# A change to a kernel

A Trainium2 kernel in raw Bass. Each change is traced through the code before it is run; then its result is given, and at the end why.

## The inputs

From the reference program:

~~~python
kernel_name = 'mk_prb_d1_jaxref_r4_50d9b7'
_drawn_inputs = setup_inputs
def setup_inputs(seed: int=0):
    np.random.seed(seed)
    _w = jnp.asarray
    def _L0_attn_setup():
        import jax, jax.numpy as jnp
        import numpy as np
        B, T, D = (8, 1024, 256)
        key = jax.random.key(seed)
        ks = jax.random.split(key, 7)
        s1 = 1.0 / np.sqrt(D)
        return {'x': jax.random.normal(ks[0], (B, T, D), dtype=jnp.float32), 'W1': jax.random.normal(ks[1], (D, D), dtype=jnp.float32) * s1, 'b1': jnp.zeros((D,), dtype=jnp.float32), 'w2': jax.random.normal(ks[2], (1, D), dtype=jnp.float32) * s1, 'b2': jnp.zeros((1,), dtype=jnp.float32), 'Wc': jax.random.normal(ks[3], (D, 2 * D), dtype=jnp.float32) * (1.0 / np.sqrt(2 * D)), 'bc': jnp.zeros((D,), dtype=jnp.float32)}
    _L0_attn_in = _L0_attn_setup()
    def _L0_ffn_setup():
        import jax, jax.numpy as jnp
        import numpy as np
        DIM = 256
        HIDDEN = 768
        SCALE = 1.0 / 127.0
        def _dequant(w_int, dtype):
            return w_int.astype(dtype) * jnp.asarray(SCALE, dtype)
        key = jax.random.key(seed)
        k_x, k_g, k_u, k_d = jax.random.split(key, 4)
        x = jax.random.normal(k_x, (4, 512, DIM), dtype=jnp.float32)
        w_gate = jax.random.randint(k_g, (HIDDEN, DIM), -127, 128, dtype=jnp.int32)
        w_up = jax.random.randint(k_u, (HIDDEN, DIM), -127, 128, dtype=jnp.int32)
        w_down = jax.random.randint(k_d, (DIM, HIDDEN), -127, 128, dtype=jnp.int32)
        return {'x': x, 'w_gate': w_gate, 'w_up': w_up, 'w_down': w_down}
    _L0_ffn_in = _L0_ffn_setup()
    _d = {'L0_attn_x': _L0_attn_in['x'], 'L0_attn_W1': _L0_attn_in['W1'], 'L0_attn_b1': _L0_attn_in['b1'], 'L0_attn_w2': _L0_attn_in['w2'], 'L0_attn_b2': _L0_attn_in['b2'], 'L0_attn_Wc': _L0_attn_in['Wc'], 'L0_attn_bc': _L0_attn_in['bc'], 'L0_ffn_w_gate': _L0_ffn_in['w_gate'], 'L0_ffn_w_up': _L0_ffn_in['w_up'], 'L0_ffn_w_down': _L0_ffn_in['w_down']}
    _x0 = _d['L0_attn_x']
    _d['L0_attn_x'] = jax.random.normal(jax.random.fold_in(jax.random.key(seed), 1), (2, 4096, 256), dtype=_x0.dtype)
    del _x0
    return _d
def setup_inputs(seed=0):
    import zlib
    import numpy as np
    out = dict(_drawn_inputs(seed))
    spreads = {'L0_attn_b1': (0.0, 0.1), 'L0_attn_bc': (0.0, 0.1)}
    factors = {}
    for name, (base, spread) in spreads.items():
        noise = np.random.default_rng([zlib.crc32(name.encode()), seed]).standard_normal(out[name].shape)
        drawn = base * np.exp(spread * noise) if base else spread * noise
        out[name] = jnp.asarray(drawn.astype(out[name].dtype))
    for name, factor in factors.items():
        out[name] = (out[name] * factor).astype(out[name].dtype)
    return out
~~~

## The kernel

This version passes the check below. Parts that the changes do not touch are left out, as marked.

~~~python
from contextlib import ExitStack
import numpy as np
import concourse.bass as bass
from concourse import mybir
F32 = mybir.dt.float32
F16 = mybir.dt.float16
BF16 = mybir.dt.bfloat16
I32 = mybir.dt.int32
ALU = mybir.AluOpType
ACT = mybir.ActivationFunctionType
AX = mybir.AxisListType
P = 128
SEQS, SEQ_LEN, D, HID = 2, 4096, 256, 768
TOKENS = SEQS * SEQ_LEN
BLK = 512
PAIR = 2 * P
NBLK = TOKENS // BLK
BLK_SEQ = SEQ_LEN // BLK
TILES = TOKENS // P
TILES_SEQ = SEQ_LEN // P
KD = D // P
KH = HID // P
EPS = 1e-5
INV127 = float(np.float32(1.0 / 127.0))
INT_LIMIT = 127.0
FLOAT_LIMIT = 8.0
X_UP = 1024.0
W_UP = 4096.0
H_UP = 0.5
BANKS = 8
STAT_GROUPS = [[0], [1, 2], [3, 4], [5, 6, 7, 8], list(range(9, NBLK))]
def plan_order():
    def ln(i):
        ahead = [[("La", i + 1, pr)] if i + 1 < NBLK else [] for pr in range(2)]
        return [("Lb", i, 0)] + ahead[0] + [("Lb", i, 1)] + ahead[1] + [("S", i, 0), ("S", i, 1)]
    def pool(i):
        before = [("C", i - 1, 0), ("C", i - 1, 1)] if i else []
        return [("N0", i), ("N", i, 0), ("N", i, 1)] + before + [("Nl", i, 0), ("Nl", i, 1)]
    def spread(into, what):
        mixed, n = [], 0
        for m, st in enumerate(into):
            mixed.append(st)
            while n < len(what) and (n + 1) * len(into) <= (m + 1) * len(what):
                mixed.append(what[n])
                n += 1
        return mixed + what[n:]
    def stats(g):
        return [("B", i) for i in STAT_GROUPS[g]] + [("T", g)]
    fill = {k: [] for k in range(NBLK)}
    for k in range(8):
        fill[k] = ln(2 * k + 1) + (ln(2 * k + 2) if k < 7 else [])
    fill[0] = spread(fill[0][:6], stats(2)) + fill[0][6:]
    fill[1] = spread(fill[1][:6], stats(3)) + fill[1][6:]
    fill[2] = spread(fill[2], [("B", i) for i in STAT_GROUPS[4][:4]])
    fill[3] = spread(fill[3][:6], [("B", i) for i in STAT_GROUPS[4][4:]] + [("T", 4)]) + fill[3][6:]
    for seq, k in ((0, BLK_SEQ // 2), (1, BLK_SEQ)):
        steps = [("M0", seq), ("M1", seq), ("M2", seq), ("M3", seq)]
        fill[k] = spread(fill[k], steps) if fill[k] else steps
    n = 0
    for k, count in enumerate(POOLS):
        for _ in range(count):
            fill[k] += pool(n)
            n += 1
    assert n == NBLK
    order = []
    for k in range(NBLK):
        rest = fill[k] + ([("C", k, 0), ("C", k, 1)] if k == NBLK - 1 else [])
        for j in range(KH):
            order.append(("G", k, j))
            if j == 0 and k:
                order.append(("Gf", k - 1))
            if j == 1 and k:
                order += [("D", k - 1, 0), ("D", k - 1, 1)]
            order += rest[len(rest) * j // KH:len(rest) * (j + 1) // KH]
    last = NBLK - 1
    return order[:-2] + [("Gf", last)] + order[-2:] + [("D", last, 0), ("D", last, 1)]
POOLS = [0] * 5 + [1, 1, 1, 1, 2, 1, 2, 1, 2, 2, 2]
ORDER = [("Wa", 0), ("Lb", 0, 0), ("La", 1, 0), ("Lb", 0, 1), ("La", 1, 1), ("Wb", 0), ("S", 0, 0), ("S", 0, 1)] \
    + plan_order()
def plan_banks():
    groups = []
    for st in ORDER:
        kind, i = st[0], st[1]
        if kind in ("Lb", "S", "D", "C", "M1", "M2", "M3"):
            groups.append(st)
        elif kind == "G":
            groups += [("Gg",) + st[1:], ("Gu",) + st[1:]]
        elif kind == "N0":
            groups += [("Ne", i), ("Nr", i)]
    return groups
GROUPS = plan_banks()
GROUP_NO = {g: n for n, g in enumerate(GROUPS)}
TANHS = [st for st in ORDER if st[0] in ("S", "C")]
TANH_NO = {g: n for n, g in enumerate(TANHS)}
def block_kernel(nc, x, w1, wc, wg, wu, wd, b1, bc, w2, b2, ident_in, tri_in, fold_in, out):
    with ExitStack() as ctx:
        def sb(name, shape, dt):
            return ctx.enter_context(nc.sbuf_tensor(name, shape, dt))
        def sem(name):
            return ctx.enter_context(nc.semaphore(name))
        bank = [ctx.enter_context(nc.psum_tensor(f"bank{n}", [P, BLK], F32)) for n in range(BANKS)]
# ... lines 102 to 105 left out
        n_int, n_w1, n_wc = KH * D, KD * D, 2 * KD * D
        wide = sb("wide", [P, 3 * n_int + n_w1 + n_wc], F32)
        wg32, wu32, wd32 = (wide[:, n * n_int:(n + 1) * n_int] for n in range(3))
        w1_32 = wide[:, 3 * n_int:3 * n_int + n_w1].rearrange("p (k n) -> p k n", k=KD)
        wc_32 = wide[:, 3 * n_int + n_w1:].rearrange("p (k n) -> p k n", k=2 * KD)
        narrow = sb("narrow", [P, 3 * n_int + 2 * (n_w1 + n_wc)], F16)
        wg16, wu16, wd16 = (narrow[:, n * n_int:(n + 1) * n_int] for n in range(3))
        w1_16 = narrow[:, 3 * n_int:3 * n_int + 2 * n_w1].rearrange("p (s k n) -> p s k n", s=2, k=KD)
        wc_16 = narrow[:, 3 * n_int + 2 * n_w1:].rearrange("p (s k n) -> p s k n", s=2, k=2 * KD)
        H_RING = 8
        h16 = wide[:, 0:H_RING * BLK].bitcast(F16).rearrange("p (s r t) -> p s r t", s=2, r=H_RING)
        h32 = wide[:, H_RING * BLK:(H_RING + 2) * BLK].rearrange("p (r t) -> p r t", r=2)
        H_RING_WIDE = 7
# ... lines 119 to 125 left out
        num = sb("num", [P, KD, BLK], F32)
# ... lines 127 to 129 left out
        ident = sb("ident", [P, P], F32)
        ident_b = sb("ident_b", [P, P], BF16)
        tri = sb("tri", [P, P], F32)
        ones = sb("ones", [P, P], F32)
        fold = sb("fold", [3 * TILES_SEQ, TILES_SEQ], BF16)
        w2b = sb("w2b", [P, D], F32)
        b2b = sb("b2b", [P, 1], F32)
        bias = sb("bias", [3 * 32, 2 * D], F32)
        bias_b = sb("bias_b", [3 * 32, 2 * D], BF16)
        ones_b = sb("ones_b", [3 * 32, P], BF16)
        junk = sb("junk", [P, D], F32)
        stats = sb("stats", [P, 4, 6], F32)
        mv = sb("mv", [P, TILES, 2], F32)
        rstd = sb("rstd", [P, TILES], F32)
        newton = sb("newton", [P, TILES], F32)
        eps = sb("eps", [P, 1], F32)
        spare = sb("spare", [P, len(STAT_GROUPS) + SEQS], F32)
        score = sb("score", [P, TILES], F32)
        ee = sb("ee", [P, TILES], F32)
        sm = sb("sm", [P, 8, TILES_SEQ + 1], F32)
# ... lines 150 to 152 left out
        guard = sb("guard", [P, 8], F32)
        flag = sb("flag", [1, 1], I32)
        s_x = [sem(f"s_x{i}") for i in range(NBLK)]
        s_w1, s_wc, s_wg, s_wu, s_wd, s_cst = map(sem, ("s_w1", "s_wc", "s_wg", "s_wu", "s_wd", "s_cst"))
        s_out = sem("s_out")
        v_set, v_ok, v_flag, v_bn, v_mv, v_rs, v_xn, v_xlo, v_s, v_h, v_hlo, v_d, v_num, v_ctx, v_clo, \
            v_y, v_m, v_w = map(sem, ("v_set", "v_ok", "v_flag", "v_bn", "v_mv", "v_rs", "v_xn", "v_xlo",
                                      "v_s", "v_h", "v_hlo", "v_d", "v_num", "v_ctx", "v_clo", "v_y",
                                      "v_m", "v_w"))
        a_sq, a_x, a_s, a_sg, a_h, a_er, a_c, a_y, a_e, a_w = map(
            sem, ("a_sq", "a_x", "a_s", "a_sg", "a_h", "a_er", "a_c", "a_y", "a_e", "a_w"))
        p_ok, p_x, p_s, p_g, p_u, p_d, p_y, p_er, p_m = map(
            sem, ("p_ok", "p_x", "p_s", "p_g", "p_u", "p_d", "p_y", "p_er", "p_m"))
        g_set, g_x, g_ex, g_w = map(sem, ("g_set", "g_x", "g_ex", "g_w"))
        N_CONST = 11
        M_STEPS = 14
        M_MAX, M_NEG, M_DEN, M_PARTS, M_T = 3, 4, 7, 13, 14
        RS_STEPS = 5
        G_SET = 8
        def half(t):
            return t.rearrange("p (a n) -> p a n", a=2)
        def tokens(i, pr):
            return slice(i * BLK + pr * PAIR, i * BLK + (pr + 1) * PAIR)
        block = ctx.enter_context(nc.Block())
        class Program:
            def __init__(self, wide_operands):
                self.wide = wide_operands
                if wide_operands:
                    self.passes = self.passes_int = [(0, 0)]
                    self.x_up = self.w_up = 1.0
                    self.silu_scale = self.up_scale = self.down_scale = 1.0
                    self.h_ring = H_RING_WIDE
                    self.weights_ready = {"Lb": [(g_set, G_SET)], "G": [(a_w, 1), (v_w, 1)], "D": [(g_w, 1)]}
                else:
                    self.passes, self.passes_int = [(0, 0), (1, 0), (0, 1)], [(0, 0), (1, 0)]
                    self.x_up, self.w_up = X_UP, W_UP
# ... lines 189 to 195 left out
            def xn(self, s, k, t):
                return xt32[:, k, t] if self.wide else xt16[:, s, k, t]
            def ctx(self, s, k, t):
                return c32[:, k, t] if self.wide else c16[:, s, k, t]
            def w1(self, s, k):
                return w1_32[:, k, :] if self.wide else w1_16[:, s, k, :]
            def wc(self, s, k):
                return wc_32[:, k, :] if self.wide else wc_16[:, s, k, :]
            def up(self, which, k, j):
                w = (wg32, wu32) if self.wide else (wg16, wu16)
                return w[which][:, k * HID + j * P:k * HID + (j + 1) * P]
            def down(self, k):
                return (wd32 if self.wide else wd16)[:, k * D:(k + 1) * D]
            def h(self, s, n, t):
                return hw[:, n % self.h_ring, t] if self.wide else h16[:, s, n % self.h_ring, t]
            def x_ready(self, i, pr):
                return (a_x if self.wide else v_xlo), 2 * i + pr + 1
            def h_ready(self, n):
                return (v_h if self.wide else v_hlo), n + 1
            def ctx_ready(self, i, k):
                return (a_c if self.wide else v_clo), KD * i + k + 1
# ... lines 217 to 240 left out
        def tanh_freed(st):
            return (v_s if st[0] == "S" else v_y), 2 * st[1] + st[2] + 1
        def bank_of(g):
            return bank[GROUP_NO[g] % BANKS]
        def token_rows(a, i, pr=None):
            lo, n = (i * BLK, BLK) if pr is None else (tokens(i, pr).start, PAIR)
            return a[lo:lo + n, :].rearrange("(t p) d -> p t d", p=P)
        @block.sync
        def _(sp):
            def load_x(i):
                sp.dma_start(xres[:, 4 * i:4 * i + 4, :], token_rows(x, i)).then_inc(s_x[i], 16)
            def halves(w):
                return w.rearrange("(k p) n -> p k n", p=P)
            load_x(0)
            sp.dma_start(w1_32, halves(w1)).then_inc(s_w1, 16)
            sp.dma_start(wc_32, halves(wc)).then_inc(s_wc, 16)
            sp.dma_start(half(wg32.bitcast(I32)), halves(wg)).then_inc(s_wg, 16)
            sp.dma_start(half(wu32.bitcast(I32)), halves(wu)).then_inc(s_wu, 16)
            load_x(1)
            load_x(2)
            sp.dma_start(wd32.bitcast(I32).rearrange("p (k n) -> p k n", k=KH), halves(wd)).then_inc(s_wd, 16)
            for i in range(3, NBLK):
                load_x(i)
            for i in range(NBLK):
                for pr in range(2):
                    sp.wait_ge(v_y if i < NBLK - 1 else v_d, 2 * i + pr + 1)
                    sp.dma_start(token_rows(out, i, pr),
                                 xres[:, 4 * i + 2 * pr:4 * i + 2 * pr + 2, :]).then_inc(s_out, 16)
            sp.wait_ge(s_out, 16 * 2 * NBLK)
        def tensor_program(pe, pg):
            def open_bank(g):
                n = GROUP_NO[g]
                if n >= BANKS:
                    pe.wait_ge(*pg.freed(GROUPS[n - BANKS]))
                return bank[n % BANKS]
            def add_bias(dst, which):
                cols = slice(which * D, (which + 1) * D)
                if pg.wide:
                    pe.matmul(dst, ones[0:1, :], bias[0:1, cols], start=True, stop=False)
                else:
                    pe.matmul(dst, ones_b[:, :], bias_b[:, cols], start=True, stop=False)
            def stage(st):
# ... lines 283 to 364 left out
                elif kind == "M3":
                    b = open_bank(st)
                    pe.wait_ge(v_m, M_STEPS * i + M_PARTS)
                    bb = b[:, :].bitcast(BF16)
                    for q in range(2):
# ... lines 370 to 373 left out
            for st in ORDER:
                if st[0] not in seen:
                    seen.add(st[0])
                    for s, count in pg.weights_ready.get(st[0], ()):
                        pe.wait_ge(s, count)
                stage(st)
        def scalar_root(act, g):
            act.wait_ge(v_mv, STAT_GROUPS[g][-1] + 1)
            t = slice(4 * STAT_GROUPS[g][0], 4 * STAT_GROUPS[g][-1] + 4)
            act.activation(rstd[:, t], mv[:, t, 1], ACT.Sqrt, bias=eps[:, 0:1]).then_inc(a_sq, 1)
            act.activation(spare[:, g:g + 1], eps[:, :], ACT.Silu)
        def scalar_program(act, pg):
            def h_hi(i, j):
                n = KH * i + j
                if n == 0:
                    act.wait_ge(v_w, 3)
                    act.wait_ge(g_w, 1)
                if n >= H_RING:
                    act.wait_ge(p_d, 2 * ((n - H_RING) // KH + 1))
                act.wait_ge(v_h, n + 1)
                act.activation(pg.h(0, n, slice(0, BLK)), h32[:, n % 2, :], ACT.Copy).then_inc(a_h, 1)
            def stage(st):
                kind, i = st[0], st[1]
                if kind == "Wa" and not pg.wide:
                    act.activation(w1_16[:, 0, :, :], w1_32, ACT.Copy, scale=W_UP).then_inc(a_w, 1)
                elif kind == "Wb" and pg.wide:
                    act.activation(wg32, wg32.bitcast(I32), ACT.Copy, scale=INV127).then_inc(a_w, 1)
                elif kind == "Wb":
                    act.activation(wg16, wg32.bitcast(I32), ACT.Copy).then_inc(a_w, 1)
                    act.activation(wc_16[:, 0, :, :], wc_32, ACT.Copy, scale=W_UP).then_inc(a_w, 1)
                elif kind == "T":
                    scalar_root(act, i)
                elif kind == "Lb":
                    pr = st[2]
                    act.wait_ge(p_x, 2 * i + pr + 1)
                    dst = xt32[:, :, tokens(i, pr)] if pg.wide else xt16[:, 0, :, tokens(i, pr)]
                    act.activation(dst, half(bank_of(st)[:, :]), ACT.Copy, scale=pg.x_up).then_inc(a_x, 1)
                elif kind in ("S", "C"):
                    pr, n = st[2], TANH_NO[st]
                    if n >= 2:
                        act.wait_ge(*tanh_freed(TANHS[n - 2]))
                    act.wait_ge(p_s if kind == "S" else p_y, 2 * i + pr + 1)
                    act.activation(th[:, n % 2, :], bank_of(st)[:, :], ACT.Tanh, scale=pg.tanh_scale) \
                        .then_inc(a_s if kind == "S" else a_y, 1)
                elif kind == "G":
                    j = st[2]
                    n = KH * i + j
                    if n >= 2:
                        act.wait_ge(v_h, n - 1)
                    act.wait_ge(p_g, n + 1)
                    act.activation(sg[:, n % 2, :], bank_of(("Gg", i, j))[:, :], ACT.Silu,
                                   scale=pg.silu_scale).then_inc(a_sg, 1)
                    if j and not pg.wide:
                        h_hi(i, j - 1)
                elif kind == "Gf" and not pg.wide:
                    h_hi(i, KH - 1)
                elif kind == "N0":
                    if i:
                        act.wait_ge(g_ex, KD * i)
                    act.wait_ge(p_er, 2 * i + 1)
                    act.activation(erow[:, :], bank_of(("Ne", i))[:, :], ACT.Copy).then_inc(a_er, 1)
                    if i:
                        act.wait_ge(v_ctx, KD * i)
                    act.wait_ge(p_er, 2 * i + 2)
                    act.activation(rrow[:, :], bank_of(("Nr", i))[:, :], ACT.Copy).then_inc(a_er, 1)
                elif kind == "Nl":
                    k = st[2]
                    if i:
                        act.wait_ge(p_y, 2 * i)
                    act.wait_ge(v_ctx, KD * i + k + 1)
                    act.activation(pg.ctx(0, k, slice(0, BLK)), ex[:, k, :], ACT.Copy).then_inc(a_c, 1)
                elif kind == "M1":
                    act.wait_ge(v_m, M_STEPS * i + M_NEG)
                    act.activation(ee[:, i * TILES_SEQ:(i + 1) * TILES_SEQ], sm[:, 0, 0:TILES_SEQ],
                                   ACT.Exp, bias=sm[:, 7, 1:2]).then_inc(a_e, 1)
                    c = len(STAT_GROUPS) + i
                    act.activation(spare[:, c:c + 1], eps[:, :], ACT.Silu)
            for st in ORDER:
                stage(st)
        def vector_stats(dve, i):
            dve.wait_ge(s_x[i], 16)
            if i:
                dve.wait_ge(v_mv, i)
            for t in range(4):
                ins = dve.bn_stats(stats[:, t, :], xres[:, 4 * i + t, :])
            ins.then_inc(v_bn, 1)
            dve.wait_ge(v_bn, i + 1)
            for t in range(4):
                ins = dve.bn_aggr(mv[:, 4 * i + t, :], stats[:, t, :])
            ins.then_inc(v_mv, 1)
        def vector_root(dve, g):
            tiles = [4 * i + t for i in STAT_GROUPS[g] for t in range(4)]
            t = slice(tiles[0], tiles[-1] + 1)
            n = [RS_STEPS * g]
            def step(ins):
                n[0] += 1
                ins.then_inc(v_rs, 1)
                dve.wait_ge(v_rs, n[0])
            dve.wait_ge(a_sq, g + 1)
            step(dve.reciprocal(rstd[:, t], rstd[:, t]))
            step(dve.scalar_tensor_tensor(out=newton[:, t], in0=mv[:, t, 1], scalar=EPS, in1=rstd[:, t],
                                          op0=ALU.add, op1=ALU.mult))
            step(dve.tensor_tensor(newton[:, t], newton[:, t], rstd[:, t], ALU.mult))
            step(dve.tensor_scalar(newton[:, t], newton[:, t], -0.5, 1.5, ALU.mult, ALU.add))
            step(dve.tensor_tensor(rstd[:, t], rstd[:, t], newton[:, t], ALU.mult))
        def vector_normalise(dve, i, pr):
            n = 2 * i + pr
            if n >= 2:
                dve.wait_ge(p_x, n - 1)
            for t in range(2):
                c = 4 * i + 2 * pr + t
                ins = dve.tensor_scalar(xnat[:, pr, t, :], xres[:, c, :], mv[:, c, 0:1], rstd[:, c:c + 1],
                                        ALU.subtract, ALU.mult)
            ins.then_inc(v_xn, 1)
        def vector_program(dve, pg):
            def h_lo(i, j):
                n = KH * i + j
                dve.wait_ge(a_h, n + 1)
                dve.tensor_tensor(pg.h(1, n, slice(0, BLK)), h32[:, n % 2, :], pg.h(0, n, slice(0, BLK)),
                                  ALU.subtract).then_inc(v_hlo, 1)
            def softmax_start(b):
                def step(ins, n):
                    ins.then_inc(v_m, 1)
                    dve.wait_ge(v_m, M_STEPS * b + n)
                dve.wait_ge(v_s, 2 * BLK_SEQ * (b + 1))
                if b:
                    dve.wait_ge(a_e, b)
                step(dve.tensor_scalar(sm[:, 0, 0:TILES_SEQ], score[:, b * TILES_SEQ:(b + 1) * TILES_SEQ],
                                       b2b[:, 0:1], None, ALU.add), 1)
                step(dve.tensor_reduce(sm[:, 7, 0:1], sm[:, 0, 0:TILES_SEQ], AX.X, ALU.max), 2)
                step(dve.tensor_copy(mxb[:, :], sm[:, 7, 0:1].to_broadcast([P, P])), 3)
            def softmax_max(b):
                dve.wait_ge(p_m, 3 * b + 1)
                dve.tensor_reduce(sm[:, 7, 1:2], bank_of(("M1", b))[:, 0:P], AX.X, ALU.max,
                                  negate=True).then_inc(v_m, 1)
            def softmax_sums(b):
                n = [M_STEPS * b + M_NEG]
                def step(ins):
                    n[0] += 1
                    ins.then_inc(v_m, 1)
                    dve.wait_ge(v_m, n[0])
                m = bank_of(("M2", b))
                before, den, r1, r2 = (sm[:, q, :] for q in range(1, 5))
# ... lines 517 to 537 left out
            def softmax_rows(b):
                dve.wait_ge(p_m, 3 * b + 3)
                m = bank_of(("M3", b))[:, :].bitcast(BF16)
                dve.tensor_copy(erT[:, b, :, :], half(m[0:3 * TILES_SEQ, 0:2 * P])).then_inc(v_m, 1)
            def stage(st):
                kind, i = st[0], st[1]
                if kind == "Wa" and not pg.wide:
                    dve.wait_ge(a_w, 1)
                    dve.scalar_tensor_tensor(out=w1_16[:, 1, :, :], in0=w1_32, scalar=W_UP,
                                             in1=w1_16[:, 0, :, :], op0=ALU.mult,
                                             op1=ALU.subtract).then_inc(v_w, 1)
                elif kind == "Wb" and pg.wide:
                    dve.tensor_scalar(wu32, wu32.bitcast(I32), INV127, None, ALU.mult).then_inc(v_w, 1)
                elif kind == "Wb":
                    dve.tensor_copy(wu16, wu32.bitcast(I32)).then_inc(v_w, 1)
                    dve.wait_ge(a_w, 3)
                    dve.scalar_tensor_tensor(out=wc_16[:, 1, :, :], in0=wc_32, scalar=W_UP,
                                             in1=wc_16[:, 0, :, :], op0=ALU.mult,
                                             op1=ALU.subtract).then_inc(v_w, 1)
                elif kind == "B":
                    vector_stats(dve, i)
                elif kind == "T":
                    vector_root(dve, i)
                elif kind == "La":
                    vector_normalise(dve, i, st[2])
                elif kind == "Lb" and not pg.wide:
                    pr = st[2]
                    dve.wait_ge(a_x, 2 * i + pr + 1)
                    dve.scalar_tensor_tensor(out=xt16[:, 1, :, tokens(i, pr)], in0=half(bank_of(st)[:, :]),
                                             scalar=X_UP, in1=xt16[:, 0, :, tokens(i, pr)],
                                             op0=ALU.mult, op1=ALU.subtract).then_inc(v_xlo, 1)
                elif kind == "S":
                    pr, n = st[2], TANH_NO[st]
                    dve.wait_ge(a_s, 2 * i + pr + 1)
                    for t in range(2):
                        c = 4 * i + 2 * pr + t
                        h = th[:, n % 2, t * D:(t + 1) * D]
                        ins = dve.tensor_tensor_reduce(h, h, w2b[:, :], 1.0, 0.0, ALU.mult, ALU.add,
                                                       score[:, c:c + 1])
                    ins.then_inc(v_s, 1)
                elif kind == "G":
                    j = st[2]
# ... lines 580 to 584 left out
                    else:
                        if n == 0:
                            dve.wait_ge(a_w, 3)
                            dve.wait_ge(g_w, 1)
                            dve.wait_ge(v_w, 3)
                        if n >= 2:
                            dve.wait_ge(v_hlo, n - 1)
# ... lines 592 to 643 left out
        def pool_program(pool, pg):
            if pg.wide:
                pool.tensor_scalar(wd32, wd32.bitcast(I32), INV127, 0.0, ALU.mult, ALU.add).then_inc(g_w, 1)
            else:
                pool.tensor_scalar(wd16, wd32.bitcast(I32), 1.0, 0.0, ALU.mult, ALU.add).then_inc(g_w, 1)
            for st in ORDER:
                if st[0] != "N":
                    continue
                _, i, k = st
                n = KD * i + k + 1
                tok = slice(i * BLK, (i + 1) * BLK)
                pool.wait_ge(*pg.x_ready(i, 1))
                if i:
                    pool.wait_ge(*pg.ctx_ready(i - 1, k))
                if pg.wide:
                    src = xt32[:, k, tok]
                else:
                    pool.tensor_tensor(ex[:, k, :], xt16[:, 0, k, tok], xt16[:, 1, k, tok],
                                       ALU.add).then_inc(g_x, 1)
                    pool.wait_ge(g_x, n)
                    src = ex[:, k, :]
                pool.wait_ge(a_er, 2 * i + 1)
                pool.tensor_tensor(ex[:, k, :], src, erow[:, :], ALU.mult).then_inc(g_ex, 1)
        def branch(eng, program, who):
            eng.wait_ge(v_flag, 1)
            narrow_ok = who.value_load(flag[0:1, 0:1], min_val=0, max_val=1)
            with who.If(narrow_ok == 1):
                program(eng, Program(False))
            with who.Else():
                program(eng, Program(True))
        def check_reduce(dve, n, w, axis):
            return dve.tensor_reduce(guard[:, n:n + 1], w, axis, ALU.max, apply_absolute_value=True)
        @block.scalar
        def _(act):
            act.dma_start(ident[:, :], ident_in).then_inc(s_cst, 16)
            act.wait_ge(v_set, 1)
            for r in range(3):
                for q, b in enumerate((b1, bc)):
                    act.dma_start(bias[32 * r:32 * r + 1, q * D:(q + 1) * D], b).then_inc(s_cst, 16)
            act.dma_start(b2b[:, :], b2.partition_broadcast(P)).then_inc(s_cst, 16)
            act.dma_start(w2b[:, :], w2.partition_broadcast(P)).then_inc(s_cst, 16)
            act.dma_start(fold[:, :], fold_in).then_inc(s_cst, 16)
            act.dma_start(tri[:, :], tri_in).then_inc(s_cst, 16)
            scalar_root(act, 0)
            scalar_root(act, 1)
            branch(act, scalar_program, nc.scalar)
        @block.tensor
        def _(pe):
            pe.wait_ge(v_ok, 1)
            pe.matmul(bank[BANKS - 1][:, 0:1], ones[:, :], guard[:, 6:7], start=True, stop=True).then_inc(p_ok, 1)
            branch(pe, tensor_program, nc.tensor)
        @block.gpsimd
        def _(pool):
            n = [0]
            def step(ins):
                n[0] += 1
                ins.then_inc(g_set, 1)
                pool.wait_ge(g_set, n[0])
            pool.wait_ge(s_cst, 16 * N_CONST)
            pool.tensor_copy(ident_b[:, :], ident[:, :])
            rest = ex[0:96, 0, :]
            step(pool.tensor_scalar(rest, bias[:, :], X_UP * W_UP, 0.0, ALU.mult, ALU.add))
            step(pool.tensor_scalar(bias_b[:, :], rest, 1.0, 0.0, ALU.mult, ALU.add))
            for row in (32, 64, 64):
                rows = slice(row, row + 32)
                step(pool.tensor_tensor(rest[rows, :], rest[rows, :], bias_b[rows, :], ALU.subtract))
                step(pool.tensor_scalar(bias_b[rows, :], rest[rows, :], 1.0, 0.0, ALU.mult, ALU.add))
            assert n[0] == G_SET
            branch(pool, pool_program, nc.gpsimd)
        @block.vector
        def _(dve):
            dve.memset(bias[:, :], 0.0)
            dve.memset(eps[:, :], EPS).then_inc(v_set, 1)
            dve.memset(ones_b[:, :], 1.0)
            dve.memset(ones[:, :], 1.0).then_inc(v_set, 1)
            n = [2]
            def step(ins):
                n[0] += 1
                ins.then_inc(v_set, 1)
                dve.wait_ge(v_set, n[0])
            vector_stats(dve, 0)
            vector_root(dve, 0)
            vector_normalise(dve, 0, 0)
            vector_normalise(dve, 0, 1)
            dve.wait_ge(s_w1, 16)
            check_reduce(dve, 0, w1_32, AX.XY)
            dve.wait_ge(s_wc, 16)
            check_reduce(dve, 1, wc_32, AX.XY)
            dve.wait_ge(s_wg, 16)
            check_reduce(dve, 2, wg32.bitcast(I32), AX.X)
            dve.wait_ge(s_wu, 16)
            check_reduce(dve, 3, wu32.bitcast(I32), AX.X)
            vector_stats(dve, 1)
            vector_stats(dve, 2)
            vector_root(dve, 1)
            dve.wait_ge(s_wd, 16)
            step(check_reduce(dve, 4, wd32.bitcast(I32), AX.X))
            step(dve.tensor_scalar(guard[:, 0:2], guard[:, 0:2], FLOAT_LIMIT, None, ALU.is_le))
            step(dve.tensor_scalar(guard[:, 2:5], guard[:, 2:5], INT_LIMIT, None, ALU.is_le))
            dve.tensor_reduce(guard[:, 6:7], guard[:, 0:5], AX.X, ALU.min).then_inc(v_ok, 1)
            dve.wait_ge(g_set, G_SET)
            dve.wait_ge(p_ok, 1)
            dve.tensor_scalar(flag[:, :], bank[BANKS - 1][0:1, 0:1], P - 0.5, None, ALU.is_gt).then_inc(v_flag, 1)
            branch(dve, vector_program, nc.vector)
def kernel(**inputs):
# ... lines 749 to 752 left out
    arrays = {
# ... lines 754 to 756 left out
        "wg": a["L0_ffn_w_gate"].T,
        "wu": a["L0_ffn_w_up"].T,
        "wd": a["L0_ffn_w_down"].T,
        "b1": a["L0_attn_b1"].reshape(1, D),
        "bc": a["L0_attn_bc"].reshape(1, D),
        "w2": a["L0_attn_w2"].reshape(D),
        "b2": a["L0_attn_b2"],
        "ident": np.eye(P, dtype=np.float32),
        "tri": np.triu(np.ones((P, P), np.float32)),
        "fold": (np.arange(rows)[:, None] % TILES_SEQ == np.arange(TILES_SEQ)[None, :])
# ... lines 767 to 770 left out
    args = [nc.dram_tensor("in_" + name, v.shape, mybir.dt.from_np(v.dtype), kind="ExternalInput").ap()
            for name, v in arrays.items()]
    out = nc.dram_tensor("out_y", (TOKENS, D), F32, kind="ExternalOutput").ap()
# ... lines 774 to 777 left out
~~~

## The check

Each version is built for the chip and then run in the instruction-level simulator with its race detector on. The run must end, and the outputs must be finite and agree with the reference within bounds. A version can fail by a data race, a semaphore race, a deadlock, NaN or inf, wrong values, a read of memory that it has not written, or a refusal by the build. The simulator fills memory that was never written with NaN and refuses most reads of bytes that still belong to an earlier tile.

## Change 1, to the kernel above

~~~diff
--- before.py
+++ after.py
@@ -28,7 +28,7 @@
 W_UP = 4096.0
 H_UP = 0.5
 BANKS = 8
-STAT_GROUPS = [[0], [1, 2], [3, 4], [5, 6, 7, 8], list(range(9, NBLK))]
+STAT_GROUPS = [[0], [1], [2], [3, 4], [5, 6], [7, 8], [9, 10], [11, 12], [13, 14, 15]]
 def plan_order():
     def ln(i):
         ahead = [[("La", i + 1, pr)] if i + 1 < NBLK else [] for pr in range(2)]
@@ -49,10 +49,8 @@
     fill = {k: [] for k in range(NBLK)}
     for k in range(8):
         fill[k] = ln(2 * k + 1) + (ln(2 * k + 2) if k < 7 else [])
-    fill[0] = spread(fill[0][:6], stats(2)) + fill[0][6:]
-    fill[1] = spread(fill[1][:6], stats(3)) + fill[1][6:]
-    fill[2] = spread(fill[2], [("B", i) for i in STAT_GROUPS[4][:4]])
-    fill[3] = spread(fill[3][:6], [("B", i) for i in STAT_GROUPS[4][4:]] + [("T", 4)]) + fill[3][6:]
+        if k + 3 < len(STAT_GROUPS):
+            fill[k] = spread(fill[k][:3], stats(k + 3)) + fill[k][3:]
     for seq, k in ((0, BLK_SEQ // 2), (1, BLK_SEQ)):
         steps = [("M0", seq), ("M1", seq), ("M2", seq), ("M3", seq)]
         fill[k] = spread(fill[k], steps) if fill[k] else steps
@@ -75,8 +73,8 @@
     last = NBLK - 1
     return order[:-2] + [("Gf", last)] + order[-2:] + [("D", last, 0), ("D", last, 1)]
 POOLS = [0] * 5 + [1, 1, 1, 1, 2, 1, 2, 1, 2, 2, 2]
-ORDER = [("Wa", 0), ("Lb", 0, 0), ("La", 1, 0), ("Lb", 0, 1), ("La", 1, 1), ("Wb", 0), ("S", 0, 0), ("S", 0, 1)] \
-    + plan_order()
+ORDER = [("T", 1), ("Wa", 0), ("Lb", 0, 0), ("Lb", 0, 1), ("La", 1, 0), ("La", 1, 1), ("Wb", 0), ("S", 0, 0),
+         ("S", 0, 1), ("B", 2), ("T", 2)] + plan_order()
 def plan_banks():
     groups = []
     for st in ORDER:
@@ -92,7 +90,7 @@
 GROUP_NO = {g: n for n, g in enumerate(GROUPS)}
 TANHS = [st for st in ORDER if st[0] in ("S", "C")]
 TANH_NO = {g: n for n, g in enumerate(TANHS)}
-def block_kernel(nc, x, w1, wc, wg, wu, wd, b1, bc, w2, b2, ident_in, tri_in, fold_in, out):
+def block_kernel(nc, x, w1, wc, wg, wu, wd, biases, w2b2_in, ident_in, tri_in, fold_in, out):
     with ExitStack() as ctx:
         def sb(name, shape, dt):
             return ctx.enter_context(nc.sbuf_tensor(name, shape, dt))
@@ -132,18 +130,20 @@
         tri = sb("tri", [P, P], F32)
         ones = sb("ones", [P, P], F32)
         fold = sb("fold", [3 * TILES_SEQ, TILES_SEQ], BF16)
-        w2b = sb("w2b", [P, D], F32)
-        b2b = sb("b2b", [P, 1], F32)
+        w2b2 = sb("w2b2", [P, D + 1], F32)
+        w2b, b2b = w2b2[:, 0:D], w2b2[:, D:D + 1]
         bias = sb("bias", [3 * 32, 2 * D], F32)
         bias_b = sb("bias_b", [3 * 32, 2 * D], BF16)
         ones_b = sb("ones_b", [3 * 32, P], BF16)
-        junk = sb("junk", [P, D], F32)
         stats = sb("stats", [P, 4, 6], F32)
         mv = sb("mv", [P, TILES, 2], F32)
         rstd = sb("rstd", [P, TILES], F32)
         newton = sb("newton", [P, TILES], F32)
-        eps = sb("eps", [P, 1], F32)
-        spare = sb("spare", [P, len(STAT_GROUPS) + SEQS], F32)
+        veps = sb("veps", [P, TILES], F32)
+        seed = sb("seed", [P, TILES], I32)
+        one = sb("one", [P, 1], F32)
+        limit = sb("limit", [P, 1], F32)
+        spare = sb("spare", [P, SEQS], F32)
         score = sb("score", [P, TILES], F32)
         ee = sb("ee", [P, TILES], F32)
         sm = sb("sm", [P, 8, TILES_SEQ + 1], F32)
@@ -155,19 +155,21 @@
         s_x = [sem(f"s_x{i}") for i in range(NBLK)]
         s_w1, s_wc, s_wg, s_wu, s_wd, s_cst = map(sem, ("s_w1", "s_wc", "s_wg", "s_wu", "s_wd", "s_cst"))
         s_out = sem("s_out")
-        v_set, v_ok, v_flag, v_bn, v_mv, v_rs, v_xn, v_xlo, v_s, v_h, v_hlo, v_d, v_num, v_ctx, v_clo, \
-            v_y, v_m, v_w = map(sem, ("v_set", "v_ok", "v_flag", "v_bn", "v_mv", "v_rs", "v_xn", "v_xlo",
+        v_set, v_ok, v_flag, v_bn, v_mv, v_rs, v_rs0, v_xn, v_xlo, v_s, v_h, v_hlo, v_d, v_num, v_ctx, v_clo, \
+            v_y, v_m, v_w = map(sem, ("v_set", "v_ok", "v_flag", "v_bn", "v_mv", "v_rs", "v_rs0", "v_xn", "v_xlo",
                                       "v_s", "v_h", "v_hlo", "v_d", "v_num", "v_ctx", "v_clo", "v_y",
                                       "v_m", "v_w"))
-        a_sq, a_x, a_s, a_sg, a_h, a_er, a_c, a_y, a_e, a_w = map(
-            sem, ("a_sq", "a_x", "a_s", "a_sg", "a_h", "a_er", "a_c", "a_y", "a_e", "a_w"))
+        a_ok, a_x, a_s, a_sg, a_h, a_er, a_c, a_y, a_e, a_w = map(
+            sem, ("a_ok", "a_x", "a_s", "a_sg", "a_h", "a_er", "a_c", "a_y", "a_e", "a_w"))
         p_ok, p_x, p_s, p_g, p_u, p_d, p_y, p_er, p_m = map(
             sem, ("p_ok", "p_x", "p_s", "p_g", "p_u", "p_d", "p_y", "p_er", "p_m"))
-        g_set, g_x, g_ex, g_w = map(sem, ("g_set", "g_x", "g_ex", "g_w"))
-        N_CONST = 11
+        g_set, g_rs, g_x, g_ex, g_w = map(sem, ("g_set", "g_rs", "g_x", "g_ex", "g_w"))
+        N_CONST = 5
         M_STEPS = 14
         M_MAX, M_NEG, M_DEN, M_PARTS, M_T = 3, 4, 7, 13, 14
-        RS_STEPS = 5
+        NEWTON, SEED_STEPS = 3, 3
+        ROOT_STEPS = 1 + 4 * NEWTON
+        MAGIC = float(0x5F3759DF)
         G_SET = 8
         def half(t):
             return t.rearrange("p (a n) -> p a n", a=2)
@@ -182,7 +184,7 @@
                     self.x_up = self.w_up = 1.0
                     self.silu_scale = self.up_scale = self.down_scale = 1.0
                     self.h_ring = H_RING_WIDE
-                    self.weights_ready = {"Lb": [(g_set, G_SET)], "G": [(a_w, 1), (v_w, 1)], "D": [(g_w, 1)]}
+                    self.weights_ready = {"Lb": [(g_set, G_SET)], "G": [(a_w, 4), (v_w, 1)], "D": [(g_w, 1)]}
                 else:
                     self.passes, self.passes_int = [(0, 0), (1, 0), (0, 1)], [(0, 0), (1, 0)]
                     self.x_up, self.w_up = X_UP, W_UP
@@ -252,14 +254,19 @@
             def halves(w):
                 return w.rearrange("(k p) n -> p k n", p=P)
             load_x(0)
+            sp.wait_ge(v_set, 1)
+            sp.dma_start(bias[0:2 * 32 + 1:32, :], biases.partition_broadcast(3)).then_inc(s_cst, 16)
+            sp.dma_start(ident[:, :], ident_in).then_inc(s_cst, 16)
+            sp.dma_start(tri[:, :], tri_in).then_inc(s_cst, 16)
+            sp.dma_start(fold[:, :], fold_in).then_inc(s_cst, 16)
+            sp.dma_start(w2b2[:, :], w2b2_in.partition_broadcast(P)).then_inc(s_cst, 16)
+            sp.dma_start(half(wg32.bitcast(I32)), halves(wg)).then_inc(s_wg, 16)
             sp.dma_start(w1_32, halves(w1)).then_inc(s_w1, 16)
+            sp.dma_start(half(wu32.bitcast(I32)), halves(wu)).then_inc(s_wu, 16)
             sp.dma_start(wc_32, halves(wc)).then_inc(s_wc, 16)
-            sp.dma_start(half(wg32.bitcast(I32)), halves(wg)).then_inc(s_wg, 16)
-            sp.dma_start(half(wu32.bitcast(I32)), halves(wu)).then_inc(s_wu, 16)
             load_x(1)
-            load_x(2)
             sp.dma_start(wd32.bitcast(I32).rearrange("p (k n) -> p k n", k=KH), halves(wd)).then_inc(s_wd, 16)
-            for i in range(3, NBLK):
+            for i in range(2, NBLK):
                 load_x(i)
             for i in range(NBLK):
                 for pr in range(2):
@@ -377,11 +384,6 @@
                     for s, count in pg.weights_ready.get(st[0], ()):
                         pe.wait_ge(s, count)
                 stage(st)
-        def scalar_root(act, g):
-            act.wait_ge(v_mv, STAT_GROUPS[g][-1] + 1)
-            t = slice(4 * STAT_GROUPS[g][0], 4 * STAT_GROUPS[g][-1] + 4)
-            act.activation(rstd[:, t], mv[:, t, 1], ACT.Sqrt, bias=eps[:, 0:1]).then_inc(a_sq, 1)
-            act.activation(spare[:, g:g + 1], eps[:, :], ACT.Silu)
         def scalar_program(act, pg):
             def h_hi(i, j):
                 n = KH * i + j
@@ -394,15 +396,8 @@
                 act.activation(pg.h(0, n, slice(0, BLK)), h32[:, n % 2, :], ACT.Copy).then_inc(a_h, 1)
             def stage(st):
                 kind, i = st[0], st[1]
-                if kind == "Wa" and not pg.wide:
-                    act.activation(w1_16[:, 0, :, :], w1_32, ACT.Copy, scale=W_UP).then_inc(a_w, 1)
-                elif kind == "Wb" and pg.wide:
+                if kind == "Wb" and pg.wide:
                     act.activation(wg32, wg32.bitcast(I32), ACT.Copy, scale=INV127).then_inc(a_w, 1)
-                elif kind == "Wb":
-                    act.activation(wg16, wg32.bitcast(I32), ACT.Copy).then_inc(a_w, 1)
-                    act.activation(wc_16[:, 0, :, :], wc_32, ACT.Copy, scale=W_UP).then_inc(a_w, 1)
-                elif kind == "T":
-                    scalar_root(act, i)
                 elif kind == "Lb":
                     pr = st[2]
                     act.wait_ge(p_x, 2 * i + pr + 1)
@@ -446,8 +441,7 @@
                     act.wait_ge(v_m, M_STEPS * i + M_NEG)
                     act.activation(ee[:, i * TILES_SEQ:(i + 1) * TILES_SEQ], sm[:, 0, 0:TILES_SEQ],
                                    ACT.Exp, bias=sm[:, 7, 1:2]).then_inc(a_e, 1)
-                    c = len(STAT_GROUPS) + i
-                    act.activation(spare[:, c:c + 1], eps[:, :], ACT.Silu)
+                    act.activation(spare[:, i:i + 1], one[:, :], ACT.Silu)
             for st in ORDER:
                 stage(st)
         def vector_stats(dve, i):
@@ -461,25 +455,40 @@
             for t in range(4):
                 ins = dve.bn_aggr(mv[:, 4 * i + t, :], stats[:, t, :])
             ins.then_inc(v_mv, 1)
-        def vector_root(dve, g):
-            tiles = [4 * i + t for i in STAT_GROUPS[g] for t in range(4)]
-            t = slice(tiles[0], tiles[-1] + 1)
-            n = [RS_STEPS * g]
+        def columns(g):
+            return slice(4 * STAT_GROUPS[g][0], 4 * STAT_GROUPS[g][-1] + 4)
+        def root_seed(dve, g):
+            t, n = columns(g), [SEED_STEPS * g]
             def step(ins):
                 n[0] += 1
                 ins.then_inc(v_rs, 1)
                 dve.wait_ge(v_rs, n[0])
-            dve.wait_ge(a_sq, g + 1)
-            step(dve.reciprocal(rstd[:, t], rstd[:, t]))
-            step(dve.scalar_tensor_tensor(out=newton[:, t], in0=mv[:, t, 1], scalar=EPS, in1=rstd[:, t],
-                                          op0=ALU.add, op1=ALU.mult))
-            step(dve.tensor_tensor(newton[:, t], newton[:, t], rstd[:, t], ALU.mult))
-            step(dve.tensor_scalar(newton[:, t], newton[:, t], -0.5, 1.5, ALU.mult, ALU.add))
-            step(dve.tensor_tensor(rstd[:, t], rstd[:, t], newton[:, t], ALU.mult))
+            dve.wait_ge(v_mv, STAT_GROUPS[g][-1] + 1)
+            step(dve.tensor_scalar(veps[:, t], mv[:, t, 1], EPS, None, ALU.add))
+            step(dve.tensor_scalar(seed[:, t], veps[:, t].bitcast(I32), 1, None, ALU.logical_shift_right))
+            step(dve.tensor_scalar(rstd[:, t].bitcast(I32), seed[:, t], -1.0, MAGIC, ALU.mult, ALU.add))
+        def root_newton(eng, s, g, done):
+            t, n = columns(g), [done]
+            def step(ins):
+                n[0] += 1
+                ins.then_inc(s, 1)
+                eng.wait_ge(s, n[0])
+            eng.wait_ge(v_rs, SEED_STEPS * (g + 1))
+            step(eng.tensor_scalar(veps[:, t], veps[:, t], -0.5, 0.0, ALU.mult, ALU.add))
+            for _ in range(NEWTON):
+                step(eng.tensor_tensor(newton[:, t], rstd[:, t], rstd[:, t], ALU.mult))
+                step(eng.tensor_tensor(newton[:, t], newton[:, t], veps[:, t], ALU.mult))
+                step(eng.tensor_scalar(newton[:, t], newton[:, t], 1.0, 1.5, ALU.mult, ALU.add))
+                step(eng.tensor_tensor(rstd[:, t], rstd[:, t], newton[:, t], ALU.mult))
+        def root_ready(i):
+            g = next(g for g, blocks in enumerate(STAT_GROUPS) if i in blocks)
+            return (v_rs0, ROOT_STEPS) if g == 0 else (g_rs, ROOT_STEPS * g)
         def vector_normalise(dve, i, pr):
             n = 2 * i + pr
             if n >= 2:
                 dve.wait_ge(p_x, n - 1)
+            if pr == 0:
+                dve.wait_ge(*root_ready(i))
             for t in range(2):
                 c = 4 * i + 2 * pr + t
                 ins = dve.tensor_scalar(xnat[:, pr, t, :], xres[:, c, :], mv[:, c, 0:1], rstd[:, c:c + 1],
@@ -499,7 +508,7 @@
                 if b:
                     dve.wait_ge(a_e, b)
                 step(dve.tensor_scalar(sm[:, 0, 0:TILES_SEQ], score[:, b * TILES_SEQ:(b + 1) * TILES_SEQ],
-                                       b2b[:, 0:1], None, ALU.add), 1)
+                                       b2b, None, ALU.add), 1)
                 step(dve.tensor_reduce(sm[:, 7, 0:1], sm[:, 0, 0:TILES_SEQ], AX.X, ALU.max), 2)
                 step(dve.tensor_copy(mxb[:, :], sm[:, 7, 0:1].to_broadcast([P, P])), 3)
             def softmax_max(b):
@@ -557,7 +566,7 @@
                 elif kind == "B":
                     vector_stats(dve, i)
                 elif kind == "T":
-                    vector_root(dve, i)
+                    root_seed(dve, i)
                 elif kind == "La":
                     vector_normalise(dve, i, st[2])
                 elif kind == "Lb" and not pg.wide:
@@ -572,7 +581,7 @@
                     for t in range(2):
                         c = 4 * i + 2 * pr + t
                         h = th[:, n % 2, t * D:(t + 1) * D]
-                        ins = dve.tensor_tensor_reduce(h, h, w2b[:, :], 1.0, 0.0, ALU.mult, ALU.add,
+                        ins = dve.tensor_tensor_reduce(h, h, w2b, 1.0, 0.0, ALU.mult, ALU.add,
                                                        score[:, c:c + 1])
                     ins.then_inc(v_s, 1)
                 elif kind == "G":
@@ -647,6 +656,8 @@
             else:
                 pool.tensor_scalar(wd16, wd32.bitcast(I32), 1.0, 0.0, ALU.mult, ALU.add).then_inc(g_w, 1)
             for st in ORDER:
+                if st[0] == "T":
+                    root_newton(pool, g_rs, st[1], ROOT_STEPS * (st[1] - 1))
                 if st[0] != "N":
                     continue
                 _, i, k = st
@@ -675,22 +686,23 @@
             return dve.tensor_reduce(guard[:, n:n + 1], w, axis, ALU.max, apply_absolute_value=True)
         @block.scalar
         def _(act):
-            act.dma_start(ident[:, :], ident_in).then_inc(s_cst, 16)
-            act.wait_ge(v_set, 1)
-            for r in range(3):
-                for q, b in enumerate((b1, bc)):
-                    act.dma_start(bias[32 * r:32 * r + 1, q * D:(q + 1) * D], b).then_inc(s_cst, 16)
-            act.dma_start(b2b[:, :], b2.partition_broadcast(P)).then_inc(s_cst, 16)
-            act.dma_start(w2b[:, :], w2.partition_broadcast(P)).then_inc(s_cst, 16)
-            act.dma_start(fold[:, :], fold_in).then_inc(s_cst, 16)
-            act.dma_start(tri[:, :], tri_in).then_inc(s_cst, 16)
-            scalar_root(act, 0)
-            scalar_root(act, 1)
+            act.wait_ge(v_set, 2)
+            act.wait_ge(s_wg, 16)
+            beyond = num[:, :, :].rearrange("p k t -> p (k t)").bitcast(BF16)[:, 0:n_int]
+            for side, sign in enumerate((1.0, -1.0)):
+                act.activation(beyond, wg32.bitcast(I32), ACT.Relu, bias=limit[:, 0:1], scale=sign,
+                               accum_out=guard[:, 5 + side:6 + side]).then_inc(a_ok, 1)
+                act.wait_ge(a_ok, side + 1)
+            act.wait_ge(s_w1, 16)
+            act.activation(w1_16[:, 0, :, :], w1_32, ACT.Copy, scale=W_UP).then_inc(a_w, 1)
+            act.activation(wg16, wg32.bitcast(I32), ACT.Copy).then_inc(a_w, 1)
+            act.wait_ge(s_wc, 16)
+            act.activation(wc_16[:, 0, :, :], wc_32, ACT.Copy, scale=W_UP).then_inc(a_w, 1)
             branch(act, scalar_program, nc.scalar)
         @block.tensor
         def _(pe):
             pe.wait_ge(v_ok, 1)
-            pe.matmul(bank[BANKS - 1][:, 0:1], ones[:, :], guard[:, 6:7], start=True, stop=True).then_inc(p_ok, 1)
+            pe.matmul(bank[BANKS - 1][:, 0:1], ones[:, :], guard[:, 7:8], start=True, stop=True).then_inc(p_ok, 1)
             branch(pe, tensor_program, nc.tensor)
         @block.gpsimd
         def _(pool):
@@ -712,8 +724,10 @@
             branch(pool, pool_program, nc.gpsimd)
         @block.vector
         def _(dve):
-            dve.memset(bias[:, :], 0.0)
-            dve.memset(eps[:, :], EPS).then_inc(v_set, 1)
+            dve.memset(bias[:, :], 0.0).then_inc(v_set, 1)
+            dve.memset(limit[:, :], -INT_LIMIT)
+            dve.memset(one[:, :], 1.0)
+            dve.memset(guard[:, :], 1.0)
             dve.memset(ones_b[:, :], 1.0)
             dve.memset(ones[:, :], 1.0).then_inc(v_set, 1)
             n = [2]
@@ -722,25 +736,24 @@
                 ins.then_inc(v_set, 1)
                 dve.wait_ge(v_set, n[0])
             vector_stats(dve, 0)
-            vector_root(dve, 0)
+            root_seed(dve, 0)
+            root_newton(dve, v_rs0, 0, 0)
             vector_normalise(dve, 0, 0)
             vector_normalise(dve, 0, 1)
             dve.wait_ge(s_w1, 16)
             check_reduce(dve, 0, w1_32, AX.XY)
+            dve.wait_ge(s_wu, 16)
+            check_reduce(dve, 2, wu32.bitcast(I32), AX.X)
             dve.wait_ge(s_wc, 16)
             check_reduce(dve, 1, wc_32, AX.XY)
-            dve.wait_ge(s_wg, 16)
-            check_reduce(dve, 2, wg32.bitcast(I32), AX.X)
-            dve.wait_ge(s_wu, 16)
-            check_reduce(dve, 3, wu32.bitcast(I32), AX.X)
             vector_stats(dve, 1)
-            vector_stats(dve, 2)
-            vector_root(dve, 1)
             dve.wait_ge(s_wd, 16)
-            step(check_reduce(dve, 4, wd32.bitcast(I32), AX.X))
-            step(dve.tensor_scalar(guard[:, 0:2], guard[:, 0:2], FLOAT_LIMIT, None, ALU.is_le))
-            step(dve.tensor_scalar(guard[:, 2:5], guard[:, 2:5], INT_LIMIT, None, ALU.is_le))
-            dve.tensor_reduce(guard[:, 6:7], guard[:, 0:5], AX.X, ALU.min).then_inc(v_ok, 1)
+            step(check_reduce(dve, 3, wd32.bitcast(I32), AX.X))
+            dve.wait_ge(a_ok, 2)
+            dve.tensor_scalar(guard[:, 5:7], guard[:, 5:7], 0.0, None, ALU.is_le)
+            dve.tensor_scalar(guard[:, 0:2], guard[:, 0:2], FLOAT_LIMIT, None, ALU.is_le)
+            step(dve.tensor_scalar(guard[:, 2:4], guard[:, 2:4], INT_LIMIT, None, ALU.is_le))
+            dve.tensor_reduce(guard[:, 7:8], guard[:, 0:7], AX.X, ALU.min).then_inc(v_ok, 1)
             dve.wait_ge(g_set, G_SET)
             dve.wait_ge(p_ok, 1)
             dve.tensor_scalar(flag[:, :], bank[BANKS - 1][0:1, 0:1], P - 0.5, None, ALU.is_gt).then_inc(v_flag, 1)
@@ -757,10 +770,8 @@
         "wg": a["L0_ffn_w_gate"].T,
         "wu": a["L0_ffn_w_up"].T,
         "wd": a["L0_ffn_w_down"].T,
-        "b1": a["L0_attn_b1"].reshape(1, D),
-        "bc": a["L0_attn_bc"].reshape(1, D),
-        "w2": a["L0_attn_w2"].reshape(D),
-        "b2": a["L0_attn_b2"],
+        "biases": np.concatenate([a["L0_attn_b1"], a["L0_attn_bc"]]),
+        "w2b2": np.concatenate([a["L0_attn_w2"].reshape(D), a["L0_attn_b2"]]),
         "ident": np.eye(P, dtype=np.float32),
         "tri": np.triu(np.ones((P, P), np.float32)),
         "fold": (np.arange(rows)[:, None] % TILES_SEQ == np.arange(TILES_SEQ)[None, :])
~~~

### Trace

**1. The diff in order.**
- `STAT_GROUPS`: nine groups instead of five. `plan_order` gives `stats(k + 3)` to `fill[k]`. `ORDER` gains `("T", 1)`, `("B", 2)`, `("T", 2)`, and `Lb(0,1)` moves ahead of `La(1,0)`.
- Arguments: `biases` and `w2b2_in` replace four inputs. `w2b2` is one tile, with `w2b` and `b2b` as slices of it.
- Buffers: `junk` and `eps` go; `veps`, `seed`, `one`, `limit` come; `spare` shrinks to two columns.
- Semaphores: `v_rs0`, `a_ok`, `g_rs` are new, `a_sq` goes, `N_CONST = 5`; the wide `G` waits for `a_w` 4.
- Sync: constants move to this queue and the loads are reordered.
- Scalar: `scalar_root` goes, weight casts move ahead of the branch, and two Relu checks write `guard[:, 5:7]`.
- Vector and Pool: the root becomes a bit-trick seed on Vector plus three Newton rounds, which run on Vector for group 0 and on Pool for the others.
- Guard columns are renumbered; the flag matmul reads column 7.

**2. Group order on Vector and Pool.** Could a `La` meet a group whose root is not yet planned? `k + 3 < 9` holds for k = 0..5, which plans groups 3..8. `fill[k]` holds `La` for blocks 2k+2 and 2k+3.
- k=0: La 2 needs group 2, planned in the head of `ORDER`. La 3 needs group 3, whose T lies in the first-three-entry mix, and La 3 comes in `ln(2)` behind it.
- k=2: La 6 needs group 4, planned at k=1. La 7 needs group 5, planned at the start of k=2.
- k=5: La 12 needs group 7 (k=4), La 13 needs group 8 (start of k=5).
- k=6: blocks 14 and 15 are in group 8.

Every T precedes its La in `ORDER`. Each B runs in ascending block order, so `v_mv` counts 1..16 without a gap.

**3. Root counts.** `root_seed` starts at `3 * g` and makes three steps, so `v_rs` ends at 3, 6, ..., 27. `root_newton` makes 1 + 4·3 = 13. Pool starts group 1 at 0, group 2 at 13, group 8 at 91, and ends at 104. `root_ready` asks for 13·g on `g_rs`, or 13 on `v_rs0` for group 0. They agree. Only Pool increments `g_rs`, only Vector the other two.

**4. Can Pool stall in front of a T that Vector needs?** Pool takes T and N in `ORDER` order. `POOLS` is zero for k = 0..4, and at k=5 `fill[k] += pool(n)` appends behind T8, so every T precedes every N. Of other engines' counts, a T waits only for `v_rs`, which Vector reaches before the matching La. Pool's leading `wd16` cast needs wd, and Vector waited for `s_wd` before raising `v_flag`. No cycle forms.

**5. Root arithmetic.** `veps` is var + EPS. The shift runs on I32 in and I32 out, raw bits. Then `seed * -1.0 + MAGIC` is fp32: the Trainium skill says the Vector engine is exact only below 2^24, and these integers are near 5e8 and 1.6e9, so roughly 64 to 128 units are lost. Against a mantissa of 2^23 that is about 1e-5 in the seed, far below its natural 3.4 percent. Three rounds bring the error to about 2e-3, 5e-6 and then fp32 rounding. `veps` becomes -0.5·v in place, after the seed has read it, and `r*r*veps + 1.5` is the right factor. Each dependent step waits for its own increment, on Pool too. Operands are fp32 SBUF columns, legal on Pool. Whether the builder takes the plain integer 1 as shift amount is not shown by these lines.

**6. Cross-engine bytes.** Pool reads `veps` and `rstd` columns after `v_rs` 3(g+1). Vector reads `rstd` after `g_rs` 13g. The wait stands only at `pr == 0`; `La(i,1)` follows it on the same queue. Groups use disjoint columns, so the next seed does not touch what Pool is working on.

**7. Scalar preamble.** `limit`, `one` and `guard` are set before the `ones` memset, whose increment makes `v_set` 2. Does that cover the earlier memsets? The Vector queue is strict FIFO per the skill, and a next op that is not held may start before its predecessor ends; still, these are equal kinds of pipelined write, issued first and written first, so the increment follows them. The first increment belongs to `bias`, the very tile Sync waits for. `step` starts at `n = [2]`, which matches two increments.

`beyond` is `num` viewed as BF16: 2·512·4 B = 4096 B, 2048 elements, and 1536 are used. The second Relu waits for `a_ok` 1. Later writers of `num` come after the branch, and Vector's flag follows `a_ok` 2. Relu(w − 127) and Relu(−w − 127) are zero for the drawn range, so the sums are 0 and `is_le 0.0` gives 1. If the accumulator carried over between the two, 0 would carry. If it added onto the 1.0 in `guard`, the flag would choose the wide program, which is meant to compute the same result.

**8. Guard columns.** 0 and 1 hold w1 and wc, 2 and 3 hold wu and wd, 4 stays 1.0 from the memset, 5 and 6 come from Scalar. The minimum over `0:7` has no unwritten byte. Columns 5:7 and 0:2 are compared with no own wait, then the 2:4 compare increments and is waited for. One op stands between the first and the wait, and the wait is on the last of three in-order ops, so the reduce sees all. `check_reduce` 0..2 are covered by the stepped `check_reduce` 3. The matmul reads `7:8` after `v_ok`.

**9. Casts ahead of the branch.** `a_w` order remains w1 (1), wg (2), wc (3), as before; Vector's `Wa` waits for 1 and `Wb` for 3. The wide path adds one, hence 4. `s_wg`, `s_w1`, `s_wc` are waited for on Scalar itself. `narrow` is a separate tile from `wide`, so casting early spoils none of the wide path's weights. The h rings overlay columns 0..5119 of `wide`, including wg, wu, wd and w1; Vector waits for `a_w` 3, `g_w` 1, `v_w` 3 at n = 0, and `h_hi` follows `v_h`. The narrow `weights_ready` is left out.

**10. Constants.** Five DMAs increment `s_cst`: bias, ident, tri, fold, w2b2, giving 80 = 16·5. `bias[0:65:32, :]` names partitions 0, 32, 64; the stepped dimension is the leading one, as the skill's DMA rule requires, and the source is a 512-vector broadcast to three. Pool waits for all five before `g_set`, and `v_flag` follows `g_set`, so `w2b`, `b2b`, `tri`, `fold` and `ident` have landed before any branch body.

**11. Reordered start and banks.** `Lb(0,1)` needs only block 0, normalised in the preamble. `La(1,0)` waits for `p_x` 1, `La(1,1)` for `p_x` 2, both already ahead in `ORDER`. Tensor, Scalar, Vector and Pool walk the same `ORDER`, and banks are recomputed from it. M0 for sequence 0 at k=4 needs `v_s` 16, reached by the S steps through `fill[3]`; sequence 1 at k=8 needs 32, reached in `fill[7]`. Block 2's load sits behind wd, and `vector_stats` waits for its own `s_x`. Uses of `eps` or `junk` in omitted lines cannot be excluded from print.

**12. Weighing.** No count, order or value came out wrong. The riskiest new access is Vector reading `rstd` that Pool finishes, closed by `dve.wait_ge(*root_ready(i))`. What remains is builder acceptance of the integer shift and the stepped partition slice. The forecast is a pass.

Verdict before the run: it passes the check (chance of passing: 84 in 100).

### Result

The version passed the check.

## Why change 1 passed

A near version deadlocked:

~~~text
DeadlockException: Deadlock detected!
simulate(): machine quiescent with 48 timeline(s) still parked — deadlock:
  core 0 I-2113: parked on SemWait { wait: SyncWait { sync_type: semaphore, id: 131, ant_name: Some("v_xlo"), wait_mode: sem_ge_imm, wait_value: Some(6), wait_reg: None }, receive_overhead_ns: 29 }
  core 0 I-218: parked on SemWait { wait: SyncWait { sync_type: semaphore, id: 133, ant_name: Some("v_h"), wait_mode: sem_ge_imm, wait_value: Some(5), wait_reg: None }, receive_overhead_ns: 8 }
~~~

From that version to this one:

~~~diff
--- before.py
+++ after.py
@@ -50,6 +50,6 @@
     for k in range(8):
         fill[k] = ln(2 * k + 1) + (ln(2 * k + 2) if k < 7 else [])
-    for k in range(7):
-        fill[k] = spread(fill[k], stats(k + 3) if k + 3 < len(STAT_GROUPS) else [])
+        if k + 3 < len(STAT_GROUPS):
+            fill[k] = spread(fill[k][:3], stats(k + 3)) + fill[k][3:]
     for seq, k in ((0, BLK_SEQ // 2), (1, BLK_SEQ)):
         steps = [("M0", seq), ("M1", seq), ("M2", seq), ("M3", seq)]
~~~

The easiest place to break is the order of a group's `T` against the `La` of its first block. At `pr == 0`, before it reads `rstd`, `vector_normalise` runs `dve.wait_ge(*root_ready(i))`; for block 3, in group 3, that is `g_rs` 39. Pool's `root_newton` waits for `v_rs` 12, which Vector's own `root_seed` raises at `T` 3. So on Vector, `T` 3 must precede `La(3,0)`.

`fill[0]` is `ln(1) + ln(2)`, 12 entries, with `La(3,0)` the eighth. The near version spread the three entries `B` 3, `B` 4, `T` 3 over all 12, after entries 4, 8 and 12. Vector reached `La(3,0)` with `T` 3 still behind it on its own queue, while Pool waited for that seed. The message fits: `v_xlo` 6 belongs to `Lb(2,1)`, which follows `La(3,0)`; a Scalar wait for `v_h` 5 likely starves behind the same stall. Vector's own park is not among the two lines shown.

`spread(fill[k][:3], stats(k + 3)) + fill[k][3:]` puts each of the three after one of the first three entries, so `T` 3 is sixth. Group k + 3 starts with block 2k + 3 for k = 0 to 5, so the same line covers every later group. The rule comes from the code's waits and in-order programs.

The trace in hindsight. The forecast was right. Step 2 decided it: it placed `T` 3 in the mix of the first three entries, ahead of `La` 3, and followed the later groups; steps 3 and 4 closed the counts and the Pool side. Recounted, 13·8 = 104 and 3·9 = 27 hold. Step 8 has one slip that changes nothing: two ops, the compares of columns 0:2 and 2:4, stand between the first compare and the wait, not one. Step 12 names the `rstd` handover as the riskiest access; the wait it quotes is safe only because of the order in step 2. The pass settles, for build and simulator, the integer shift amount of step 5, the stepped `bias` slice of step 10, and the doubt about left-out uses of `eps` or `junk` in step 11. The pass alone does not settle the accumulator question of step 7, since either branch is meant to give the result. The chip: not run.

To carry over. When a computation is split so that one engine seeds it, another finishes it and the first then waits for the result, check in the interleaved order that every seed step stands ahead of the first step on that queue that waits for its group.
